# A change to a kernel

A Trainium2 kernel in raw Bass for eight cores. Each change is traced through the code before it is run; then its result is given, and at the end why.

## The inputs

From the reference program:

~~~python
kernel_name = 'mk_cond_seq_d1_seqx_r2_7b0f0c'
~~~

The reference program's inputs, by name, type and shape, before any split over the cores:

~~~text
x: float32 [2, 2048, 512]
cond_1024: float32 [2, 512]
L0_cond_ln1_w: float32 [512]
L0_cond_ln1_b: float32 [512]
L0_cond_ln2_w: float32 [512]
L0_cond_ln2_b: float32 [512]
L0_cond_ada_w: float32 [512, 3072]
L0_cond_ada_b: float32 [3072]
L0_cond_qkv_w: float32 [512, 1536]
L0_cond_qkv_b: float32 [1536]
L0_cond_proj_w: float32 [512, 512]
L0_cond_proj_b: float32 [512]
L0_cond_fc1_w: float32 [512, 2048]
L0_cond_fc1_b: float32 [2048]
L0_cond_fc2_w: float32 [2048, 512]
L0_cond_fc2_b: float32 [512]
~~~

## The kernel

This version passes the check below. Parts that the changes do not touch are left out, as marked.

~~~python
from contextlib import ExitStack
import numpy as np
import concourse.bass as bass
from concourse import mybir
F32 = mybir.dt.float32
F32R = mybir.dt.float32r
ALU = mybir.AluOpType
ACT = mybir.ActivationFunctionType
AX_X = mybir.AxisListType.X
NCORES = 8
P = 128
B, L, D = 2, 2048, 512
H, HD = 16, 32
FF = 4 * D
LN_EPS = 1e-5
KT = D // P
FT = FF // P
PER_ROW = NCORES // B
CH = L // PER_ROW
NCH = L // CH
TT = CH // P
HG = P // HD
NG = H // HG
NKT = L // P
SCALE = 1.0 / float(np.sqrt(np.float32(HD)))
NADA = 6
STACK = 3 * HD
C_COND, C_LN1W, C_LN1B, C_LN2W, C_LN2B = 0, 4, 8, 12, 16
C_ADAB = 20
C_QKVB = C_ADAB + NADA * KT
C_FC1B = C_QKVB + 3 * KT
N_COLS = C_FC1B + FT
OUT = []
# ... lines 34 to 42 left out
U = {item: u for u, item in enumerate(OUT)}
FIRST = [U[("k", c, 0)] for c in range(NCH)] + [len(OUT)]
KQ = [item for item in OUT if item[0] in "kq"]
NBANK = 3
NST = 3
MXQ = HG * TT
MX = MXQ * NCH
AHEAD = 8
TURN_AT = NKT - 2
MX_COUNTS = (HG,) * TURN_AT + (2, AHEAD - 2)
RING = 4
LAG = 2
PAIRS, QUADS = NKT // 2, NKT // 4
LAST = NG - 1
EARLY = 4
def split_terms(a_hi, a_lo, b_hi, b_lo):
    return ((a_hi, b_hi), (a_hi, b_lo), (a_lo, b_hi))
def max_use(s, k):
    return (MX + 1) * s + k
def turn_use(s):
    return (MX + 1) * s + MX
MX_INSIDE = ((0,) * 9 + (2, 3, 3), (1,) * 9 + (3,) * 3, (1,) * 9 + (3,) * 3, (2, 2, 0, 0, 5, 5, 6, 8))
def maxima_in_phase1(u):
    counts = [n for chunk in MX_INSIDE for n in chunk]
    at = sum(counts[:u])
    return [(m // MX, m % MX) for m in range(at, at + counts[u])]
HEADS = range(HG)
DVE_ADDS = {5: [("quad", 0, 0)], 7: [("quad", 0, 1)], 8: [("quad", 0, 2)], 9: [("quad", 0, 3)]}
QUADS_BY_POOL = (1,)
RUNNING = 6
DVE_ADDS_LAST = {6: [("running", 1, j) for j in HEADS], 8: [("running", 2, j) for j in HEADS],
                 9: [("pair", 3, j) for j in HEADS] + [("running", 3, j) for j in HEADS], 11: [("running", 4, j) for j in HEADS],
                 12: [("running", 5, j) for j in HEADS], 15: [("pair", 7, j) for j in HEADS]}
def dve_adds(s):
    return DVE_ADDS_LAST if s == LAST else DVE_ADDS
def maxima_in_step(s, kt):
    if kt < TURN_AT:
        return [(s + 1, k) for k in range(AHEAD + sum(MX_COUNTS[:kt]), AHEAD + sum(MX_COUNTS[:kt + 1]))] if s + 1 < NG else []
    return [(s + 2, k) for k in range(sum(MX_COUNTS[TURN_AT:kt]), sum(MX_COUNTS[TURN_AT:kt + 1]))] if s + 2 < NG else []
def tile_at(pos):
    return pos - 1
def on_dve(s, what, which):
    return any((what, which, 0) in adds for adds in dve_adds(s).values())
def by_dve(s, p):
    return on_dve(s, "pair", p)
def quad_engine(s, q):
    if on_dve(s, "quad", q):
        return "dve"
    return "pool" if s < LAST and q in QUADS_BY_POOL else None
def sum_units(s):
    if s == LAST:
        return [(0, True), (RUNNING, False), (RUNNING + 1, True)]
    units = []
    for q in range(QUADS):
        if quad_engine(s, q):
            units.append((2 * q, True))
        else:
            units += [(2 * q, False), (2 * q + 1, True)]
    return units
SUMS_AT = {0: 10, 2: 12, 4: 15, 5: NKT + 1, 6: NKT + 1, 7: NKT + 2}
SUMS_AT_LAST = {0: NKT, 6: NKT, 7: NKT}
DEN_AT, RECIP_AT, NORM_AT = 3, 6, 10
def pair_slot(s, p):
    return p % 4 if s < LAST or p == 0 else 1 + (p - 1) % 3
def all_summed(s):
    return sum(ends for a in range(s + 1) for _, ends in sum_units(a))
def sums_at(s, p):
    return (SUMS_AT_LAST if s == LAST else SUMS_AT)[p]
def overlay(nc, ctx, name, *layouts):
    made, size = {}, 0
    for layout in layouts:
        with ExitStack() as trial:
            for n, shape, dt in layout:
                made[n] = trial.enter_context(nc.sbuf_tensor(n, shape, dt))
        size = max(size, sum(int(np.prod(shape[1:])) for _, shape, _ in layout))
    ctx.enter_context(nc.sbuf_tensor(f"{name}_space", [P, size], F32))
    return made
def build(nc, ins, out):
    with ExitStack() as ctx:
        def sb(name, shape, dt=F32):
            return ctx.enter_context(nc.sbuf_tensor(name, shape, dt))
        def sem(name):
            return ctx.enter_context(nc.semaphore(name))
        k_dram = nc.dram_tensor("k_dram", [NG, 2, P, L], F32)
        q_dram = nc.dram_tensor("q_dram", [NG, 2, P, CH], F32)
        rec_dram = nc.dram_tensor("rec_dram", [HG, CH], F32)
        ident = sb("ident", [P, P])
        pick4 = sb("pick4", [P, P])
        ones = sb("ones", [P, HD])
# ... lines 132 to 145 left out
        W = [P, KT, D]
# ... lines 147 to 183 left out
        prob, pair = [r[f"prob{n}"] for n in range(RING)], [r[f"pair{n}"] for n in range(4)]
# ... lines 185 to 191 left out
        bank = [ctx.enter_context(nc.psum_tensor(f"bank{n}", [P, CH], F32)) for n in range(8)]
# ... lines 193 to 195 left out
        o_ps, den_ps = bank[6], bank[7]
# ... lines 197 to 214 left out
        zeroed, pick_zeroed, consts_set, ident_done, ones_set = sem("zeroed"), sem("pick_zeroed"), sem("consts_set"), sem("ident_done"), sem("ones_set")
# ... lines 216 to 220 left out
        stats_done, mv_done, eps_done, rstd_done = sem("stats_done"), sem("mv_done"), sem("eps_done"), sem("rstd_done")
        xn_done, turned, h32_done, hT_hi_done, hT_done = sem("xn_done"), sem("turned"), sem("h32_done"), sem("hT_hi_done"), sem("hT_done")
        out_full, hi_done = sem("out_full"), sem("hi_done")
        out_free = [sem(f"out_free{n}") for n in range(NBANK)]
        mx_full, mx_free, m16_done, mrow_done = sem("mx_full"), sem("mx_free"), sem("m16_done"), sem("mrow_done")
        s_full, exp_done, values_done, sums_done = sem("s_full"), sem("exp_done"), sem("values_done"), sem("sums_done")
        pool_pairs, dve_pairs, pool_quads, dve_quads, running_sums = sem("pool_pairs"), sem("dve_pairs"), sem("pool_quads"), sem("dve_quads"), sem("running_sums")
        o_copied, den_copied, rec_done, norm_done = sem("o_copied"), sem("den_copied"), sem("rec_done"), sem("norm_done")
        den_spread, rec_stored, rec_loaded, den_turned, rec_spread, rec_turned = sem("den_spread"), sem("rec_stored"), sem("rec_loaded"), sem("den_turned"), sem("rec_spread"), sem("rec_turned")
        wp_gated, wp_hi_done, wp_lo_done, res_biased = sem("wp_gated"), sem("wp_hi_done"), sem("wp_lo_done"), sem("res_biased")
        w1_hi_done, w1_lo_done = sem("w1_hi_done"), sem("w1_lo_done")
        w2_gated, w2_hi_done, w2_lo_done = sem("w2_gated"), sem("w2_hi_done"), sem("w2_lo_done")
        a_hi_done, a_hi_tiles, a_lo_done = sem("a_hi_done"), sem("a_hi_tiles"), sem("a_lo_done")
# ... lines 234 to 236 left out
        def freed(u):
            return out_free[u % NBANK], u // NBANK + 1
        def stored(n):
            kind, c, g = KQ[n]
            return (k_stored[g], 16 * (c + 1)) if kind == "k" else (q_stored[g], 16)
        def score_bank(n):
            m = n - HG * NKT * LAST
            return ring_ps[n % NBANK] if m < 0 else (ring_ps + mx_ps)[m % (2 * NBANK)]
        def f_bank(f):
            return bank[f - 2] if 2 <= f < EARLY else f_ps[f % 2]
        def last_in_bank(f):
            return f - EARLY if f < EARLY + 2 else f - 2
        def turn_bank(n):
            return tr_first[n] if n < TT else tr_ps[n % 2]
        def pair_added(s, p, j):
            mine = by_dve(s, p)
            before = sum(by_dve(a, b) == mine for a in range(NG) for b in range(PAIRS) if (a, b) < (s, p))
            return (dve_pairs if mine else pool_pairs), HG * before + j + 1
        def quad_added(s, q, j):
            by = quad_engine(s, q)
            before = sum(quad_engine(a, b) == by for a in range(NG) for b in range(QUADS) if (a, b) < (s, q))
            return (dve_quads if by == "dve" else pool_quads), HG * before + j + 1
        def running_added(p, j):
            return HG * (p - 1) + j + 1
        def add_pair(engine, s, p, j):
            n = PAIRS * s + p
            if s == LAST and p >= 4:
                engine.wait_ge(running_sums, running_added(p - 3, j))
            elif j == 0 and n >= 4:
                engine.wait_ge(sums_done, (n - 4) // 2 + 1)
            engine.wait_ge(exp_done, HG * (NKT * s + 2 * p + 1) + j + 1)
            engine.tensor_tensor(pair[pair_slot(s, p)][:, j, :], prob[2 * p % RING][:, j, :], prob[(2 * p + 1) % RING][:, j, :],
                                 ALU.add).then_inc(dve_pairs if by_dve(s, p) else pool_pairs, 1)
        def add_quad(engine, s, q, j):
            engine.wait_ge(*pair_added(s, 2 * q, j))
            engine.wait_ge(*pair_added(s, 2 * q + 1, j))
            even, odd = pair[2 * q % 4], pair[(2 * q + 1) % 4]
            engine.tensor_tensor(even[:, j, :], even[:, j, :], odd[:, j, :], ALU.add).then_inc(
                dve_quads if quad_engine(s, q) == "dve" else pool_quads, 1)
        def add_running(engine, s, p, j):
            if p == 1:
                engine.wait_ge(*pair_added(s, 0, j))
            else:
                engine.wait_ge(running_sums, running_added(p - 1, j))
            engine.wait_ge(*pair_added(s, p, j))
            engine.tensor_tensor(pair[0][:, j, :], pair[0][:, j, :], pair[pair_slot(s, p)][:, j, :], ALU.add).then_inc(running_sums, 1)
        x_v = ins["x"].rearrange("(t p) d -> p t d", p=P)
        out_v = out.rearrange("(t p) d -> p t d", p=P)
        block = ctx.enter_context(nc.Block())
        @block.sync
        def _(sp):
            def load_x(h):
                if h >= 2:
                    sp.wait_ge(xn_done, 2 * h - 2)
                sp.dma_start(x_in[h % 2][:, :, :], x_v[:, 2 * h:2 * h + 2, :]).then_inc(x_loaded[h % 2], 16)
            def load_ada(n):
                sp.dma_start(ada[n][:, :, :], ins["ada_w"][n].rearrange("(k p) n -> p k n", p=P)).then_inc(ada_loaded[n], 16)
            def load_wk(n):
                half = slice(2 * n, 2 * n + 2)
                sp.dma_start(w_raw[0][:, half, :], ins["qkv_w"].rearrange("(k p) n -> p k n", p=P)[:, half, D:2 * D]).then_inc(wk_loaded[n], 16)
            def stage_out(n, u):
                kind, c, g = KQ[n]
                sp.wait_ge(*freed(u))
                dst = k_dram[g, :, :, c * CH:(c + 1) * CH] if kind == "k" else q_dram[g, :, :, :]
                sp.dma_start(dst.rearrange("s p t -> p s t"), st[n % NST][:, :, :].bitcast(F32)).then_inc(stored(n)[0], 16)
            def load_k(g, c):
                sp.wait_ge(k_stored[g], 16 * (c + 1))
                for at, half in enumerate((0, 0, 1)):
                    sp.dma_start(ks[g % 2][at * HD:(at + 1) * HD, :, c * CH:(c + 1) * CH].bitcast(F32),
                                 k_dram[g, half, :, c * CH:(c + 1) * CH].rearrange("(j p) t -> p j t", p=HD)).then_inc(k_loaded[g][c], 16)
            def load_q(g):
                sp.wait_ge(q_stored[g], 16)
                for at, half in enumerate((0, 1, 0)):
                    sp.dma_start(qs[g % 3][at * HD:(at + 1) * HD, :, :].bitcast(F32),
                                 q_dram[g, half].rearrange("(j p) t -> p j t", p=HD)).then_inc(q_loaded[g], 16)
            def store_max(s):
                sp.wait_ge(mrow_done, s + 1)
                sp.dma_start(qs[s % 3][STACK:STACK + 1, :, :].bitcast(F32).rearrange("o j (q p) -> o (j q) p", p=P),
                             mrow[:, :].bitcast(F32)).then_inc(m_loaded[s], 16)
            def invert(s):
                sp.wait_ge(den_copied, s + 1)
                sp.dma_start(den_flat[:, :], rec[0:P:HD, :].rearrange("j (r q) -> j r q", r=HD)).then_inc(den_spread, 16)
                sp.wait_ge(rec_done, s + 1)
                sp.dma_start(rec_dram[:, :].rearrange("j (r q) -> (j r) q", r=HD), rec_flat[:, :]).then_inc(rec_stored, 16)
                sp.wait_ge(rec_stored, 16 * (s + 1))
                sp.dma_start(rec[:, :], rec_dram[:, None, :].to_broadcast([HG, HD, CH])).then_inc(rec_loaded, 16)
            sp.dma_start(cols[:, :], ins["cols"]).then_inc(cols_loaded, 16)
            load_x(0)
# ... lines 325 to 383 left out
            def load_w1(n):
                sp.dma_start(w1_raw[n][:, :, :], ins["fc1_w"].rearrange("(k p) n -> p k n", p=P)[:, :, n * D:(n + 1) * D]).then_inc(w1_loaded[n], 16)
            def load_w2(n):
                sp.dma_start(w2_raw[n][:, :, :], ins["fc2_w"].rearrange("(f p) n -> p f n", p=P)[:, 4 * n:4 * n + 4, :]).then_inc(w2_loaded[n], 16)
            load_w1(0)
            invert(2)
            sp.wait_ge(s_full, HG * NKT * NG)
            load_w2(0)
            sp.wait_ge(values_done, NKT * NG)
            sp.wait_ge(pool_pairs, pair_added(LAST, PAIRS - 2, HG - 1)[1])
            sp.wait_ge(dve_pairs, pair_added(LAST, PAIRS - 1, HG - 1)[1])
            for n in range(1, 4):
                load_w1(n)
                load_w2(n)
                if n == 1:
                    sp.wait_ge(norm_done, LAST + TT)
                    sp.dma_start(b2_bc[:, :], ins["fc2_b"][None, :].to_broadcast([P, D])).then_inc(b2_loaded, 16)
# ... lines 401 to 405 left out
        def _(pool):
# ... lines 407 to 409 left out
            nc.gpsimd.affine_select(out=ident[:, :], in_=ident[:, :], compare_op=ALU.not_equal, fill=1.0, base=0,
                                    pattern=[[-1, P]], channel_multiplier=1).then_inc(ident_done, 1)
            nc.gpsimd.memset(ones[:, :], 1.0).then_inc(consts_set, 1)
            def rstds(n, slot):
                pool.wait_ge(eps_done, n + 1)
                nc.gpsimd.tensor_tensor(rstd[:, slot:slot + 1], var_eps[:, slot:slot + 1], minus_half[:, :], ALU.pow).then_inc(rstd_done, 1)
# ... lines 416 to 423 left out
            nc.gpsimd.memset(ks[0][STACK:STACK + 1, :, :].bitcast(F32), 1.0).then_inc(ones_set, 1)
            pool.wait_ge(ones_set, 1)
            for n in range(TT, NKT):
                rstds(n, n % TT)
            for s in range(NG):
                for p in range(PAIRS):
                    if not by_dve(s, p):
                        for j in range(HG):
                            add_pair(pool, s, p, j)
                    if p % 2 == 1 and quad_engine(s, p // 2) == "pool":
                        for j in range(HG):
                            add_quad(pool, s, p // 2, j)
            def gate_w2(n):
                pool.wait_ge(w2_loaded[n], 16)
                nc.gpsimd.tensor_tensor(w2_raw[n][:, :, :], w2_raw[n][:, :, :], gates[:, 1:2, :].to_broadcast([P, 4, D]), ALU.mult).then_inc(w2_gated, 1)
# ... lines 439 to 447 left out
            for k in range(TT):
                pool.wait_ge(xm_done, k + 1)
                nc.gpsimd.tensor_tensor(xres[:, k, :], xres[:, k, :], b2_bc[:, :], ALU.add).then_inc(x1_biased, 1)
        @block.tensor
        def _(pe):
            def partials(dst, n, sem_):
                pe.wait_ge(ada_loaded[n], 16)
                for k in range(KT):
                    last = nc.tensor.matmul(dst[k * HD:(k + 1) * HD, :], silu_rep[:, k, :], ada[n][:, k, :], start=True, stop=True)
                last.then_inc(sem_, 1)
            def columns(dst, n, sem_):
                for m in range(KT):
                    last = nc.tensor.matmul(dst[:, m:m + 1], part[:, n % 2, m * P:(m + 1) * P], pick4[:, 0:1], start=True, stop=True)
                last.then_inc(sem_, 1)
            def transposes(n):
                pe.wait_ge(xn_done, n + 1)
                if n >= TT:
                    pe.wait_ge(h32_done, n - 1)
                for j in range(KT):
                    last = nc.tensor.transpose(turn_bank(n)[:, j, :], xn[n % 2][:, j * P:(j + 1) * P], ident[:, :])
                last.then_inc(turned, 1)
            def maximum(s, k):
                c, j, q = k // MXQ, k // TT % HG, k % TT
                if k == 0:
                    pe.wait_ge(q_loaded[s], 48)
                if j == 0 and q == 0:
                    pe.wait_ge(k_loaded[s][c], 48)
                n = max_use(s, k)
                if n >= NBANK:
                    pe.wait_ge(mx_free, n - NBANK + 1)
                nc.tensor.matmul(mx_ps[n % NBANK][:, :], qs[s % 3][0:STACK, j, q * P:(q + 1) * P],
                                 ks[s % 2][0:STACK, j, c * CH:(c + 1) * CH], start=True, stop=True).then_inc(mx_full, 1)
            def turn_max(s):
                n = turn_use(s)
                pe.wait_ge(m16_done, s + 1)
                pe.wait_ge(mx_free, n - NBANK + 1)
                nc.tensor.transpose(mx_ps[n % NBANK][0:MXQ, 0:P], m16[:, :], ident[:, :]).then_inc(mx_full, 1)
# ... lines 485 to 539 left out
            def first_outputs(u, half):
                pe.wait_ge(hT_done, 2 * half + 2)
                tok, f = slice(half * CH // 2, (half + 1) * CH // 2), slice(u * P, (u + 1) * P)
                for k in range(KT):
                    if half == 0 and u == 0 and k % 2 == 0:
                        pe.wait_ge(wk_lo_done, k // 2 + 1)
                    for n, (lhs, rhs) in enumerate(split_terms(w_hi[0][:, k, f], w_lo[0][:, k, f], hT_hi[0][:, k, tok], hT_lo[0][:, k, tok])):
                        last = nc.tensor.matmul(ring_ps[u][:, tok], lhs, rhs, start=(k == 0 and n == 0), stop=(k == KT - 1 and n == 2))
                if half == 1:
                    last.then_inc(out_full, 1)
# ... lines 550 to 562 left out
            def score(s, kt, j):
                n = HG * (NKT * s + kt) + j
                m = n - HG * NKT * LAST
                if m >= 2 * NBANK:
                    pe.wait_ge(exp_done, n - 2 * NBANK + 1)
                elif m >= NBANK:
                    pe.wait_ge(mx_free, turn_use(LAST) + 1)
# ... lines 570 to 573 left out
                else:
                    pe.wait_ge(exp_done, n - NBANK + 1)
                nc.tensor.matmul(score_bank(n)[:, :], ks[s % 2][:, j, kt * P:(kt + 1) * P], qs[s % 3][:, j, :],
                                 start=True, stop=True).then_inc(s_full, 1)
            def values(s, kt):
                if kt == 0 and s >= 1:
                    pe.wait_ge(o_copied, s)
                pe.wait_ge(exp_done, HG * (NKT * s + kt + 1))
                for j in range(HG):
                    f = slice(s * P + j * HD, s * P + (j + 1) * HD)
                    last = nc.tensor.matmul(o_ps[j * HD:(j + 1) * HD, :], vs[:, kt, f], prob[kt % RING][:, j, :],
                                            start=(kt == 0), stop=(kt == NKT - 1))
                last.then_inc(values_done, 1)
            def key_sums(s, p, ends):
                if p == 0 and s >= 1:
                    pe.wait_ge(den_copied, s)
                if s == LAST and p == 0:
                    pe.wait_ge(running_sums, running_added(RUNNING - 1, HG - 1))
                else:
                    pe.wait_ge(*(quad_added(s, p // 2, HG - 1) if quad_engine(s, p // 2) else pair_added(s, p, HG - 1)))
                for j in range(HG):
                    last = nc.tensor.matmul(den_ps[j * HD:(j + 1) * HD, :], ones[:, :], pair[pair_slot(s, p)][:, j, :],
                                            start=(p == 0), stop=((p, ends) == sum_units(s)[-1]))
                if ends:
                    last.then_inc(sums_done, 1)
            def proj(k, g):
                tok = slice(k * P, (k + 1) * P)
                for n, (lhs, rhs) in enumerate(split_terms(a_hi[:, g, tok], a_lo[:, g, tok], wp_hi[:, g, :], wp_lo[:, g, :])):
                    last = nc.tensor.matmul(proj_ps[k][:, :], lhs, rhs, start=(g == 0 and n == 0), stop=(g == LAST and n == 2))
                return last
            for s in range(NG):
                pe.wait_ge(m_loaded[s], 16)
# ... lines 606 to 610 left out
                for kt in range(NKT):
                    todo = maxima_in_step(s, kt)
                    turning = s + 1 < NG and kt == TURN_AT
                    for j in range(HG):
                        score(s, kt, j)
                        if turning and j == 2:
                            turn_max(s + 1)
                        if not turning or j == HG - 1:
                            for m in todo[len(todo) * j // HG:len(todo) * (j + 1) // HG] if not turning else todo:
                                maximum(*m)
                        if j == 0:
                            if kt >= LAG:
                                values(s, kt - LAG)
                            elif s >= 1:
                                values(s - 1, NKT - LAG + kt)
                    for p, ends in sum_units(s):
                        if sums_at(s, p) == kt:
                            key_sums(s, p, ends)
                    if s >= 1:
                        for p, ends in sum_units(s - 1):
                            if sums_at(s - 1, p) == NKT + kt:
                                key_sums(s - 1, p, ends)
            def turn_den():
                pe.wait_ge(den_copied, NG)
                for q in range(TT):
                    last = nc.tensor.transpose(den_turn[:, q, :], rec[:, q * P:(q + 1) * P], ident[:, :])
                last.then_inc(den_turned, 1)
            def turn_rec():
                pe.wait_ge(rec_spread, 1)
                for q in range(TT):
                    last = nc.tensor.transpose(rec_ps[:, q * P:(q + 1) * P], rec[:, q * P:(q + 1) * P], ident[:, :])
                last.then_inc(rec_turned, 1)
            def proj_last(k):
                pe.wait_ge(a_lo_done, LAST + k + 1)
                proj(k, LAST).then_inc(proj_full, 1)
            def turn_m(k):
                pe.wait_ge(xm_done, k + 1)
                if k == 0:
                    pe.wait_ge(o_copied, NG)
                if k >= 2:
                    pe.wait_ge(h32m_done, k - 1)
                for j in range(KT):
                    last = nc.tensor.transpose(tr_ps[k % 2][:, j, :], xm[k % 2][:, j * P:(j + 1) * P], ident[:, :])
                last.then_inc(xm_turned, 1)
            values(LAST, NKT - 2)
            values(LAST, NKT - 1)
            for p, ends in sum_units(LAST):
                if sums_at(LAST, p) >= NKT:
                    key_sums(LAST, p, ends)
            def fc1(f, half=None):
                if half is None:
                    if f % 4 == 0:
                        pe.wait_ge(w1_lo_done, f // 4 + 1)
                    pe.wait_ge(g32_done, last_in_bank(f) + 1)
                    tok = slice(0, CH)
                else:
                    tok = slice(half * CH // 2, (half + 1) * CH // 2)
                n, at = f // 4, slice(f % 4 * P, (f % 4 + 1) * P)
                for k in range(KT):
                    for m, (lhs, rhs) in enumerate(split_terms(w1_hi[n][:, k, at], w1_lo[n][:, k, at], h2_hi[:, k, tok], h2_lo[:, k, tok])):
                        last = nc.tensor.matmul(f_bank(f)[:, tok], lhs, rhs, start=(k == 0 and m == 0), stop=(k == KT - 1 and m == 2))
                if half != 0:
                    last.then_inc(f_full, 1)
# ... lines 674 to 688 left out
            def early_fc1(f):
                if f == 0:
                    pe.wait_ge(w1_lo_done, 1)
                    pe.wait_ge(norm_done, LAST + TT)
                    pe.wait_ge(h2_done, 2)
                if f >= 2:
                    pe.wait_ge(x1_done, f - 1)
                fc1(f, 0)
# ... lines 697 to 733 left out
        def _(act):
            def modulate(n):
                act.wait_ge(mod_done, 2)
                act.wait_ge(turned, n + 1)
                if n >= 2:
                    act.wait_ge(hT_done, n - 1)
                for j in range(KT):
                    last = nc.scalar.activation(h32[n % 2][:, j, :], turn_bank(n)[:, j, :], ACT.Identity,
                                                bias=mod_b[:, 0, j:j + 1], scale=mod_w[:, 0, j:j + 1])
                last.then_inc(h32_done, 1)
            act.wait_ge(cols_loaded, 16)
            nc.scalar.activation(expc[:, :], cols[:, C_COND:C_COND + KT], ACT.Exp, scale=-1.0).then_inc(expc_done, 1)
            for n in range(2):
                act.wait_ge(part_full, n + 1)
                nc.scalar.activation(part[:, n, :], mx_ps[n][:, :], ACT.Copy).then_inc(part_done, 1)
            def upper(n):
                act.wait_ge(w_loaded[n], 16)
                nc.scalar.activation(w_hi[n][:, :, :], w_raw[n][:, :, :], ACT.Copy).then_inc(w_hi_done, 1)
            def upper_k(n):
                act.wait_ge(wk_loaded[n], 16)
                nc.scalar.activation(w_hi[0][:, 2 * n:2 * n + 2, :], w_raw[0][:, 2 * n:2 * n + 2, :], ACT.Copy).then_inc(wk_hi_done[n], 1)
            upper_k(0)
# ... lines 756 to 762 left out
            for u, (kind, c, i) in enumerate(OUT):
                src = ring_ps[u % NBANK]
                if kind in "kq":
                    n = KQ.index((kind, c, i))
                    act.wait_ge(out_full, u + 1)
                    if n >= NST:
                        act.wait_ge(*stored(n - NST))
                    at = C_QKVB + (KT if kind == "k" else 0) + i
                    nc.scalar.activation(st[n % NST][:, 0, :], src[:, :], ACT.Identity, bias=cols[:, at:at + 1]).then_inc(hi_done, 1)
                elif kind == "v":
                    act.wait_ge(out_full, u + 1)
                    nc.scalar.activation(vs[:, TT * c + i, :], src[:, :], ACT.Copy).then_inc(out_free[u % NBANK], 1)
                elif kind == "part":
                    act.wait_ge(out_full, u + 1)
                    nc.scalar.activation(part[:, i % 2, :], src[:, :], ACT.Copy).then_inc(out_free[u % NBANK], 1)
                pos = u - FIRST[c]
                at = tile_at(pos)
                if c + 1 < NCH and at in (1, 3, 5, 7):
                    modulate(TT * (c + 1) + at // 2)
            def exponential(s, kt, j):
                n = NKT * s + kt
                act.wait_ge(s_full, HG * n + j + 1)
                if n >= RING:
                    act.wait_ge(values_done, n - RING + 1)
                    act.wait_ge(*pair_added((n - RING) // NKT, (n - RING) % NKT // 2, j))
                nc.scalar.activation(prob[kt % RING][:, j, :], score_bank(HG * n + j)[:, :], ACT.Exp, scale=SCALE).then_inc(exp_done, 1)
            def copy_outputs(s):
                act.wait_ge(values_done, NKT * (s + 1))
                nc.scalar.activation(aT[:, s, :], o_ps[:, :], ACT.Copy).then_inc(o_copied, 1)
            def upper1(n):
                act.wait_ge(w1_loaded[n], 16)
                if n == 1:
                    act.wait_ge(sums_done, all_summed(LAST))
                nc.scalar.activation(w1_hi[n][:, :, :], w1_raw[n][:, :, :], ACT.Copy).then_inc(w1_hi_done, 1)
            def copy_denominators(s):
                act.wait_ge(sums_done, all_summed(s))
                if s >= 1:
                    act.wait_ge(norm_done, s)
                nc.scalar.activation(rec[:, :], den_ps[:, :], ACT.Copy).then_inc(den_copied, 1)
            for s in range(NG):
                for kt in range(NKT):
# ... lines 804 to 811 left out
            def upper_a(k):
                act.wait_ge(norm_done, LAST + k + 1)
                tok, at = slice(k * P, (k + 1) * P), C_QKVB + 2 * KT + LAST
                nc.scalar.activation(a_hi[:, LAST, tok], aT[:, LAST, tok], ACT.Identity, bias=cols[:, at:at + 1]).then_inc(a_hi_tiles, 1)
            def upper2(n):
                act.wait_ge(w2_gated, n + 1)
                if n == 0:
                    act.wait_ge(values_done, NKT * NG)
                nc.scalar.activation(w2_hi[n][:, :, :], w2_raw[n][:, :, :], ACT.Copy).then_inc(w2_hi_done, 1)
            def upper_m(k):
                act.wait_ge(xm_turned, k + 1)
                if k >= 2:
                    act.wait_ge(h2_done, k - 1)
                for j in range(KT):
                    last = nc.scalar.activation(h32m[k % 2][:, j, :], tr_ps[k % 2][:, j, :], ACT.Identity,
                                                bias=mod_b[:, 1, j:j + 1], scale=mod_w[:, 1, j:j + 1])
                last.then_inc(h32m_done, 1)
                act.wait_ge(h32m_done, k + 1)
                nc.scalar.activation(h2_hi[:, :, k * P:(k + 1) * P], h32m[k % 2][:, :, :], ACT.Copy).then_inc(h2_hi_done, 1)
            upper_a(0)
# ... lines 832 to 851 left out
        def _(dve):
            def tile_stats(n, x, slot):
                nc.vector.bn_stats(stats[:, slot, :], x).then_inc(stats_done, 1)
                dve.wait_ge(stats_done, n + 1)
                nc.vector.tensor_copy(scrap[:, 0:2], cols[:, 0:2])
                nc.vector.bn_aggr(mv[:, slot, :], stats[:, slot, :]).then_inc(mv_done, 1)
                dve.wait_ge(mv_done, n + 1)
                nc.vector.tensor_scalar(var_eps[:, slot:slot + 1], mv[:, slot, 1:2], LN_EPS, None, ALU.add).then_inc(eps_done, 1)
            def x_stats(n):
                dve.wait_ge(x_loaded[n // 2 % 2], 16 * (n // 4 + 1))
                tile_stats(n, x_in[n // 2 % 2][:, n % 2, :], n % TT)
            def normalise(n):
                dve.wait_ge(rstd_done, n + 1)
                if n >= 2:
                    dve.wait_ge(turned, n - 1)
                slot = n % TT
                nc.vector.tensor_scalar(xn[n % 2][:, :], x_in[n // 2 % 2][:, n % 2, :], mv[:, slot, 0:1], rstd[:, slot:slot + 1],
                                        ALU.subtract, ALU.mult).then_inc(xn_done, 1)
            def split_h(n):
                c, tok = n // TT, slice(n % TT * P, (n % TT + 1) * P)
                dve.wait_ge(h32_done, n + 1)
                if n % TT == 0 and c >= 1:
                    dve.wait_ge(out_full, max(FIRST[max(c - 1, 0)], 1))
                nc.vector.tensor_copy(hT_hi[c % 2][:, :, tok], h32[n % 2][:, :, :]).then_inc(hT_hi_done, 1)
                dve.wait_ge(hT_hi_done, n + 1)
                nc.vector.tensor_tensor(hT_lo[c % 2][:, :, tok], h32[n % 2][:, :, :], hT_hi[c % 2][:, :, tok].bitcast(F32),
                                        ALU.subtract).then_inc(hT_done, 1)
            def lower(n):
                dve.wait_ge(w_hi_done, n)
                nc.vector.tensor_tensor(w_lo[n][:, :, :], w_raw[n][:, :, :], w_hi[n][:, :, :].bitcast(F32), ALU.subtract).then_inc(w_lo_done, 1)
            def modulation(n):
                lw, lb = ((C_LN1W, C_LN1B), (C_LN2W, C_LN2B))[n]
                scale, shift = mod[:, 2 * n + 1, :], mod[:, 2 * n, :]
                nc.vector.scalar_tensor_tensor(mod_w[:, n, :], scale, 1.0, cols[:, lw:lw + KT], ALU.add, ALU.mult).then_inc(mod_done, 1)
                nc.vector.scalar_tensor_tensor(mod_t[:, n, :], scale, 1.0, cols[:, lb:lb + KT], ALU.add, ALU.mult).then_inc(mod_tmp, 1)
                dve.wait_ge(mod_tmp, n + 1)
                nc.vector.tensor_tensor(mod_b[:, n, :], mod_t[:, n, :], shift, ALU.add).then_inc(mod_done, 1)
            def maximum(s, k):
                n = max_use(s, k)
                c, jq = k // MXQ, k % MXQ
                dve.wait_ge(mx_full, n + 1)
                nc.vector.tensor_reduce(mpart[:, jq, c:c + 1], mx_ps[n % NBANK][:, :], AX_X, ALU.max).then_inc(mx_free, 1)
            def combine(s):
                dve.wait_ge(mx_free, max_use(s, MX - 1) + 1)
                nc.vector.tensor_reduce(m16[:, :], mpart[:, :, :], AX_X, ALU.max).then_inc(m16_done, 1)
            def negate(s):
                n = turn_use(s)
                dve.wait_ge(mx_full, n + 1)
                if s >= 1:
                    dve.wait_ge(m_loaded[s - 1], 16)
                nc.vector.tensor_scalar(mrow[:, :], mx_ps[n % NBANK][0:MXQ, 0:P], -1.0, None, ALU.mult).then_inc(mrow_done, 1)
                dve.wait_ge(mrow_done, s + 1)
                nc.vector.tensor_copy(scrap[:, 0:2], cols[:, 0:2]).then_inc(mx_free, 1)
# ... lines 905 to 918 left out
            def modulation_column(n):
                dve.wait_ge(col_full, n + 1)
                nc.vector.tensor_tensor(mod[:, n, :], ring_ps[n][:, 0:KT], cols[:, C_ADAB + n * KT:C_ADAB + (n + 1) * KT], ALU.add).then_inc(col_done, 1)
                if n == 1:
                    dve.wait_ge(col_done, 2)
                    modulation(0)
# ... lines 925 to 973 left out
            def reciprocals(s):
                dve.wait_ge(den_spread, 16 * (s + 1))
                nc.vector.reciprocal(rec_flat[:, :], den_flat[:, :]).then_inc(rec_done, 1)
            def late_work():
                def gate_wp():
                    dve.wait_ge(wp_loaded, 16)
                    nc.vector.tensor_tensor(wp_raw[:, :, :], wp_raw[:, :, :], gates[:, 0:1, :].to_broadcast([P, KT, D]), ALU.mult).then_inc(wp_gated, 1)
                def gate_bias():
                    dve.wait_ge(tail_loaded, 32)
                    nc.vector.tensor_tensor(bp_bc[:, :], bp_bc[:, :], gates[:, 0, :], ALU.mult).then_inc(res_biased, 1)
                def add_bias():
                    dve.wait_ge(res_biased, 1)
                    nc.vector.tensor_tensor(xres[:, :, :], xres[:, :, :], bp_bc[:, :].rearrange("p (o d) -> p o d", o=1).to_broadcast([P, TT, D]), ALU.add).then_inc(res_biased, 1)
                def wp_upper():
                    dve.wait_ge(wp_gated, 1)
                    nc.vector.tensor_copy(wp_hi[:, :, :], wp_raw[:, :, :]).then_inc(wp_hi_done, 1)
                def wp_lower():
                    dve.wait_ge(wp_hi_done, 1)
                    nc.vector.tensor_tensor(wp_lo[:, :, :], wp_raw[:, :, :], wp_hi[:, :, :].bitcast(F32), ALU.subtract).then_inc(wp_lo_done, 1)
                def w1_upper():
                    dve.wait_ge(w1_loaded[0], 16)
                    nc.vector.tensor_copy(w1_hi[0][:, :, :], w1_raw[0][:, :, :]).then_inc(w1_hi_done, 1)
                def w1_lower():
                    dve.wait_ge(w1_hi_done, 1)
                    nc.vector.tensor_tensor(w1_lo[0][:, :, :], w1_raw[0][:, :, :], w1_hi[0][:, :, :].bitcast(F32), ALU.subtract).then_inc(w1_lo_done, 1)
                def split_a(g):
                    at = C_QKVB + 2 * KT + g
                    dve.wait_ge(norm_done, g + 1)
                    dve.wait_ge(res_biased, 2)
                    nc.vector.tensor_scalar(a_hi[:, g, :], aT[:, g, :], cols[:, at:at + 1], None, ALU.add).then_inc(a_hi_done, 1)
                    dve.wait_ge(a_hi_done, g + 1)
                    nc.vector.scalar_tensor_tensor(a_lo[:, g, :], aT[:, g, :], cols[:, at:at + 1], a_hi[:, g, :].bitcast(F32),
                                                   ALU.add, ALU.subtract).then_inc(a_lo_done, 1)
                return {4: [gate_wp, wp_upper, wp_lower], 5: [gate_bias, add_bias], 6: [w1_upper], 9: [w1_lower, lambda: split_a(0)],
                        14: [lambda: split_a(1)], 15: [lambda: split_a(2)]}
            late = late_work()
            for s in range(NG):
                for kt in range(NKT):
                    if s + 1 < NG and kt == TURN_AT:
                        combine(s + 1)
                        negate(s + 1)
                    for m in maxima_in_step(s, kt):
                        maximum(*m)
                    for what, which, j in dve_adds(s).get(kt, ()):
                        {"pair": add_pair, "quad": add_quad, "running": add_running}[what](dve, s, which, j)
                    if s >= 1:
                        if kt == RECIP_AT:
                            reciprocals(s - 1)
                        if kt == NORM_AT:
                            dve.wait_ge(rec_loaded, 16 * s)
                            dve.wait_ge(o_copied, s)
# ... lines 1025 to 1028 left out
            def normalise_a(k):
                tok = slice(k * P, (k + 1) * P)
                nc.vector.tensor_tensor(aT[:, LAST, tok], aT[:, LAST, tok], rec_ps[:, tok], ALU.mult).then_inc(norm_done, 1)
            def lower_a(k):
                tok, at = slice(k * P, (k + 1) * P), C_QKVB + 2 * KT + LAST
                dve.wait_ge(a_hi_tiles, k + 1)
                nc.vector.scalar_tensor_tensor(a_lo[:, LAST, tok], aT[:, LAST, tok], cols[:, at:at + 1], a_hi[:, LAST, tok].bitcast(F32),
                                               ALU.add, ALU.subtract).then_inc(a_lo_done, 1)
            def residual(k):
                dve.wait_ge(proj_full, k + 1)
                dve.wait_ge(res_biased, 2)
                nc.vector.tensor_tensor(xres[:, k, :], proj_ps[k][:, :], xres[:, k, :], ALU.add).then_inc(x1_done, 1)
                dve.wait_ge(x1_done, k + 1)
                tile_stats(NKT + k, xres[:, k, :], k)
            def normalise_m(k):
                dve.wait_ge(rstd_done, NKT + k + 1)
                if k >= 2:
                    dve.wait_ge(xm_turned, k - 1)
                nc.vector.tensor_scalar(xm[k % 2][:, :], xres[:, k, :], mv[:, k, 0:1], rstd[:, k:k + 1], ALU.subtract, ALU.mult).then_inc(xm_done, 1)
            def split_m(k):
                tok = slice(k * P, (k + 1) * P)
                dve.wait_ge(h2_hi_done, k + 1)
                nc.vector.tensor_tensor(h2_lo[:, :, tok], h32m[k % 2][:, :, :], h2_hi[:, :, tok].bitcast(F32), ALU.subtract).then_inc(h2_done, 1)
# ... lines 1052 to 1055 left out
            nc.vector.tensor_copy(rec[:, :].rearrange("p (n r) -> p n r", r=HD),
                                  rec_flat[:, :].rearrange("p (n o) -> p n o", o=1).to_broadcast([P, TT * HG, HD])).then_inc(rec_spread, 1)
            dve.wait_ge(rec_turned, 1)
            dve.wait_ge(o_copied, NG)
            def lower2(n):
                dve.wait_ge(w2_hi_done, n + 1)
                nc.vector.tensor_tensor(w2_lo[n][:, :, :], w2_raw[n][:, :, :], w2_hi[n][:, :, :].bitcast(F32), ALU.subtract).then_inc(w2_lo_done, 1)
            def lower1(n):
                dve.wait_ge(w1_hi_done, n + 1)
                nc.vector.tensor_tensor(w1_lo[n][:, :, :], w1_raw[n][:, :, :], w1_hi[n][:, :, :].bitcast(F32), ALU.subtract).then_inc(w1_lo_done, 1)
            def quarter2(k):
                dve.wait_ge(w2_hi_done, 1)
                done = nc.vector.tensor_tensor(w2_lo[0][:, k, :], w2_raw[0][:, k, :], w2_hi[0][:, k, :].bitcast(F32), ALU.subtract)
                if k == KT - 1:
                    done.then_inc(w2_lo_done, 1)
            def quarter1(k):
                dve.wait_ge(w1_hi_done, 2)
                done = nc.vector.tensor_tensor(w1_lo[1][:, k, :], w1_raw[1][:, k, :], w1_hi[1][:, k, :].bitcast(F32), ALU.subtract)
                if k == KT - 1:
                    done.then_inc(w1_lo_done, 1)
# ... lines 1076 to 1118 left out
_COLUMNS = ("ln1_w", "ln1_b", "ln2_w", "ln2_b", "ada_b", "qkv_b", "fc1_b")
_WHOLE = ("qkv_w", "ada_b", "proj_w", "proj_b", "fc1_w", "fc2_w", "fc2_b")
def build_program(nc, shapes):
    ins = {name: nc.dram_tensor(f"in_{name}", shape, F32, kind="ExternalInput").ap() for name, shape in shapes.items()}
    out = nc.dram_tensor("out_0", (CH, D), F32, kind="ExternalOutput").ap()
    build(nc, ins, out)
# ... lines 1125 to 1132 left out
    for core in range(NCORES):
# ... lines 1134 to 1146 left out
~~~

## The check

Each version is built for the chip and then run in the instruction-level simulator with its race detector on. The run must end, and the outputs must be finite and agree with the reference within bounds. A version can fail by a data race, a semaphore race, a deadlock, NaN or inf, wrong values, a read of memory that it has not written, or a refusal by the build. The simulator fills memory that was never written with NaN and refuses most reads of bytes that still belong to an earlier tile. The race detector takes semaphore waits and drains, with what follows from them, as order. Queue order serves between TensorE's matmuls and transposes, except in the row-tile case below; on another engine it does not order a compute instruction's write after an earlier compute instruction's read, whatever the distance. It also counts as data races, when nothing orders them, two engines on one PSUM bank and 32-partition quadrant, reads included; two matmuls from different row tiles of one tiling mode into one bank and quadrant; and two Pool instructions in which different Q7 cores both read or both write the same 16 partitions, the cores being counted from each operand's start partition. A wait on an engine's compute instruction covers its earlier compute instructions. Most reads of SBUF or PSUM bytes last written under another tensor's name are refused, padding included.

## Change 1, to the kernel above

~~~diff
--- before.py
+++ after.py
@@ -69,12 +69,13 @@
 HEADS = range(HG)
 DVE_ADDS = {5: [("quad", 0, 0)], 7: [("quad", 0, 1)], 8: [("quad", 0, 2)], 9: [("quad", 0, 3)]}
 QUADS_BY_POOL = (1,)
-RUNNING = 6
-DVE_ADDS_LAST = {6: [("running", 1, j) for j in HEADS], 8: [("running", 2, j) for j in HEADS],
-                 9: [("pair", 3, j) for j in HEADS] + [("running", 3, j) for j in HEADS], 11: [("running", 4, j) for j in HEADS],
-                 12: [("running", 5, j) for j in HEADS], 15: [("pair", 7, j) for j in HEADS]}
+LAST_PAIRS = (0, 2, 4, 5)
+LAST_PAIR_AT = {0: 6, 2: 10, 4: 14, 5: 16}
+FIRST_DIRECT = 2
+def paired(s, p):
+    return s < LAST or p in LAST_PAIRS
 def dve_adds(s):
-    return DVE_ADDS_LAST if s == LAST else DVE_ADDS
+    return {} if s == LAST else DVE_ADDS
 def maxima_in_step(s, kt):
     if kt < TURN_AT:
         return [(s + 1, k) for k in range(AHEAD + sum(MX_COUNTS[:kt]), AHEAD + sum(MX_COUNTS[:kt + 1]))] if s + 1 < NG else []
@@ -90,8 +91,6 @@
         return "dve"
     return "pool" if s < LAST and q in QUADS_BY_POOL else None
 def sum_units(s):
-    if s == LAST:
-        return [(0, True), (RUNNING, False), (RUNNING + 1, True)]
     units = []
     for q in range(QUADS):
         if quad_engine(s, q):
@@ -100,14 +99,11 @@
             units += [(2 * q, False), (2 * q + 1, True)]
     return units
 SUMS_AT = {0: 10, 2: 12, 4: 15, 5: NKT + 1, 6: NKT + 1, 7: NKT + 2}
-SUMS_AT_LAST = {0: NKT, 6: NKT, 7: NKT}
 DEN_AT, RECIP_AT, NORM_AT = 3, 6, 10
 def pair_slot(s, p):
-    return p % 4 if s < LAST or p == 0 else 1 + (p - 1) % 3
+    return p % 4 if s < LAST else LAST_PAIRS.index(p)
 def all_summed(s):
-    return sum(ends for a in range(s + 1) for _, ends in sum_units(a))
-def sums_at(s, p):
-    return (SUMS_AT_LAST if s == LAST else SUMS_AT)[p]
+    return QUADS * (s + 1) if s < LAST else QUADS * LAST + 1
 def overlay(nc, ctx, name, *layouts):
     made, size = {}, 0
     for layout in layouts:
@@ -224,7 +220,7 @@
         out_free = [sem(f"out_free{n}") for n in range(NBANK)]
         mx_full, mx_free, m16_done, mrow_done = sem("mx_full"), sem("mx_free"), sem("m16_done"), sem("mrow_done")
         s_full, exp_done, values_done, sums_done = sem("s_full"), sem("exp_done"), sem("values_done"), sem("sums_done")
-        pool_pairs, dve_pairs, pool_quads, dve_quads, running_sums = sem("pool_pairs"), sem("dve_pairs"), sem("pool_quads"), sem("dve_quads"), sem("running_sums")
+        pool_pairs, dve_pairs, pool_quads, dve_quads = sem("pool_pairs"), sem("dve_pairs"), sem("pool_quads"), sem("dve_quads")
         o_copied, den_copied, rec_done, norm_done = sem("o_copied"), sem("den_copied"), sem("rec_done"), sem("norm_done")
         den_spread, rec_stored, rec_loaded, den_turned, rec_spread, rec_turned = sem("den_spread"), sem("rec_stored"), sem("rec_loaded"), sem("den_turned"), sem("rec_spread"), sem("rec_turned")
         wp_gated, wp_hi_done, wp_lo_done, res_biased = sem("wp_gated"), sem("wp_hi_done"), sem("wp_lo_done"), sem("res_biased")
@@ -250,19 +246,15 @@
             return tr_first[n] if n < TT else tr_ps[n % 2]
         def pair_added(s, p, j):
             mine = by_dve(s, p)
-            before = sum(by_dve(a, b) == mine for a in range(NG) for b in range(PAIRS) if (a, b) < (s, p))
+            before = sum(paired(a, b) and by_dve(a, b) == mine for a in range(NG) for b in range(PAIRS) if (a, b) < (s, p))
             return (dve_pairs if mine else pool_pairs), HG * before + j + 1
         def quad_added(s, q, j):
             by = quad_engine(s, q)
             before = sum(quad_engine(a, b) == by for a in range(NG) for b in range(QUADS) if (a, b) < (s, q))
             return (dve_quads if by == "dve" else pool_quads), HG * before + j + 1
-        def running_added(p, j):
-            return HG * (p - 1) + j + 1
         def add_pair(engine, s, p, j):
-            n = PAIRS * s + p
-            if s == LAST and p >= 4:
-                engine.wait_ge(running_sums, running_added(p - 3, j))
-            elif j == 0 and n >= 4:
+            n = PAIRS * s + pair_slot(s, p) if s == LAST else PAIRS * s + p
+            if j == 0 and n >= 4:
                 engine.wait_ge(sums_done, (n - 4) // 2 + 1)
             engine.wait_ge(exp_done, HG * (NKT * s + 2 * p + 1) + j + 1)
             engine.tensor_tensor(pair[pair_slot(s, p)][:, j, :], prob[2 * p % RING][:, j, :], prob[(2 * p + 1) % RING][:, j, :],
@@ -273,13 +265,6 @@
             even, odd = pair[2 * q % 4], pair[(2 * q + 1) % 4]
             engine.tensor_tensor(even[:, j, :], even[:, j, :], odd[:, j, :], ALU.add).then_inc(
                 dve_quads if quad_engine(s, q) == "dve" else pool_quads, 1)
-        def add_running(engine, s, p, j):
-            if p == 1:
-                engine.wait_ge(*pair_added(s, 0, j))
-            else:
-                engine.wait_ge(running_sums, running_added(p - 1, j))
-            engine.wait_ge(*pair_added(s, p, j))
-            engine.tensor_tensor(pair[0][:, j, :], pair[0][:, j, :], pair[pair_slot(s, p)][:, j, :], ALU.add).then_inc(running_sums, 1)
         x_v = ins["x"].rearrange("(t p) d -> p t d", p=P)
         out_v = out.rearrange("(t p) d -> p t d", p=P)
         block = ctx.enter_context(nc.Block())
@@ -390,8 +375,7 @@
             sp.wait_ge(s_full, HG * NKT * NG)
             load_w2(0)
             sp.wait_ge(values_done, NKT * NG)
-            sp.wait_ge(pool_pairs, pair_added(LAST, PAIRS - 2, HG - 1)[1])
-            sp.wait_ge(dve_pairs, pair_added(LAST, PAIRS - 1, HG - 1)[1])
+            sp.wait_ge(*pair_added(LAST, LAST_PAIRS[-1], HG - 1))
             for n in range(1, 4):
                 load_w1(n)
                 load_w2(n)
@@ -427,7 +411,7 @@
                 rstds(n, n % TT)
             for s in range(NG):
                 for p in range(PAIRS):
-                    if not by_dve(s, p):
+                    if paired(s, p) and not by_dve(s, p):
                         for j in range(HG):
                             add_pair(pool, s, p, j)
                     if p % 2 == 1 and quad_engine(s, p // 2) == "pool":
@@ -587,15 +571,28 @@
             def key_sums(s, p, ends):
                 if p == 0 and s >= 1:
                     pe.wait_ge(den_copied, s)
-                if s == LAST and p == 0:
-                    pe.wait_ge(running_sums, running_added(RUNNING - 1, HG - 1))
+                if s == LAST:
+                    pe.wait_ge(*pair_added(s, p, HG - 1))
                 else:
                     pe.wait_ge(*(quad_added(s, p // 2, HG - 1) if quad_engine(s, p // 2) else pair_added(s, p, HG - 1)))
                 for j in range(HG):
                     last = nc.tensor.matmul(den_ps[j * HD:(j + 1) * HD, :], ones[:, :], pair[pair_slot(s, p)][:, j, :],
-                                            start=(p == 0), stop=((p, ends) == sum_units(s)[-1]))
+                                            start=(s < LAST and p == 0), stop=(s < LAST and (p, ends) == sum_units(s)[-1]))
                 if ends:
                     last.then_inc(sums_done, 1)
+            def direct_sums(kt):
+                if kt == FIRST_DIRECT:
+                    pe.wait_ge(den_copied, LAST)
+                for j in range(HG):
+                    last = nc.tensor.matmul(den_ps[j * HD:(j + 1) * HD, :], ones[:, :], prob[kt % RING][:, j, :],
+                                            start=(kt == FIRST_DIRECT), stop=(kt == NKT - 1))
+                if kt == NKT - 1:
+                    last.then_inc(sums_done, 1)
+            def values_last(kt):
+                pe.wait_ge(exp_done, HG * (NKT * LAST + kt + 1))
+                if not paired(LAST, kt // 2):
+                    direct_sums(kt)
+                values(LAST, kt)
             def proj(k, g):
                 tok = slice(k * P, (k + 1) * P)
                 for n, (lhs, rhs) in enumerate(split_terms(a_hi[:, g, tok], a_lo[:, g, tok], wp_hi[:, g, :], wp_lo[:, g, :])):
@@ -619,16 +616,22 @@
                             for m in todo[len(todo) * j // HG:len(todo) * (j + 1) // HG] if not turning else todo:
                                 maximum(*m)
                         if j == 0:
-                            if kt >= LAG:
+                            if kt >= LAG and s == LAST:
+                                values_last(kt - LAG)
+                                for p in LAST_PAIRS:
+                                    if LAST_PAIR_AT[p] == kt:
+                                        key_sums(s, p, False)
+                            elif kt >= LAG:
                                 values(s, kt - LAG)
                             elif s >= 1:
                                 values(s - 1, NKT - LAG + kt)
-                    for p, ends in sum_units(s):
-                        if sums_at(s, p) == kt:
-                            key_sums(s, p, ends)
+                    if s < LAST:
+                        for p, ends in sum_units(s):
+                            if SUMS_AT[p] == kt:
+                                key_sums(s, p, ends)
                     if s >= 1:
                         for p, ends in sum_units(s - 1):
-                            if sums_at(s - 1, p) == NKT + kt:
+                            if SUMS_AT[p] == NKT + kt:
                                 key_sums(s - 1, p, ends)
             def turn_den():
                 pe.wait_ge(den_copied, NG)
@@ -652,11 +655,9 @@
                 for j in range(KT):
                     last = nc.tensor.transpose(tr_ps[k % 2][:, j, :], xm[k % 2][:, j * P:(j + 1) * P], ident[:, :])
                 last.then_inc(xm_turned, 1)
-            values(LAST, NKT - 2)
-            values(LAST, NKT - 1)
-            for p, ends in sum_units(LAST):
-                if sums_at(LAST, p) >= NKT:
-                    key_sums(LAST, p, ends)
+            values_last(NKT - 2)
+            key_sums(LAST, LAST_PAIRS[-1], False)
+            values_last(NKT - 1)
             def fc1(f, half=None):
                 if half is None:
                     if f % 4 == 0:
@@ -784,7 +785,8 @@
                 act.wait_ge(s_full, HG * n + j + 1)
                 if n >= RING:
                     act.wait_ge(values_done, n - RING + 1)
-                    act.wait_ge(*pair_added((n - RING) // NKT, (n - RING) % NKT // 2, j))
+                    if paired((n - RING) // NKT, (n - RING) % NKT // 2):
+                        act.wait_ge(*pair_added((n - RING) // NKT, (n - RING) % NKT // 2, j))
                 nc.scalar.activation(prob[kt % RING][:, j, :], score_bank(HG * n + j)[:, :], ACT.Exp, scale=SCALE).then_inc(exp_done, 1)
             def copy_outputs(s):
                 act.wait_ge(values_done, NKT * (s + 1))
@@ -1015,7 +1017,7 @@
                     for m in maxima_in_step(s, kt):
                         maximum(*m)
                     for what, which, j in dve_adds(s).get(kt, ()):
-                        {"pair": add_pair, "quad": add_quad, "running": add_running}[what](dve, s, which, j)
+                        {"pair": add_pair, "quad": add_quad}[what](dve, s, which, j)
                     if s >= 1:
                         if kt == RECIP_AT:
                             reciprocals(s - 1)
~~~

### Trace

1. The diff in order.
 - Constants: the `running` adds go. `LAST_PAIRS = (0, 2, 4, 5)`, `LAST_PAIR_AT`, `FIRST_DIRECT` and `paired` arrive, and `dve_adds(LAST)` is empty.
 - `sum_units`, `pair_slot`, `all_summed`: new slots for step 3 and a new total of `sums_done`.
 - Semaphore `running_sums` and `add_running` go. `pair_added` and `add_pair` count only paired entries.
 - SP: one `pool_pairs` wait before w1/w2 loads 1 to 3.
 - Pool loop: skips unpaired pairs.
 - PE: `key_sums` flags, plus new `direct_sums` and `values_last` on `den_ps` (bank 7) and `prob`. The loop and the tail are reordered.
 - ACT `exponential`: conditional pair wait. DVE dispatch table: `running` goes.

2. Constants: NG=4, LAST=3, HG=4, NKT=16, PAIRS=8, QUADS=4, RING=4. Coverage of the key sum in step 3: pairs 0, 2, 4, 5 hold kt 0,1,4,5,8,9,10,11. The direct tiles are those with `not paired(LAST, kt // 2)`: kt 2,3,6,7,12,13,14,15. Together they make 16 tiles, each once. `key_sums` runs for p=0 at kt 6, p=2 at 10 and p=4 at 14. `LAST_PAIR_AT[5]` is 16, which the loop never reaches, but the tail calls `key_sums(LAST, LAST_PAIRS[-1], False)`. All four pairs are summed once.

3. Does a `start` come too late and erase a term? PE at kt=4, j=0 runs `values_last(2)`, hence `direct_sums(2)` with start=True for j=0..3, each into its own 32-partition quadrant. The first `key_sums(3,0)` is at kt=6, after `values_last(4)`. By the Trainium skill's PSUM page, `first_mm` clears bits over bank times written quadrants, and later matmuls without it accumulate. One start per quadrant comes first, and everything later adds. The previous group's last unit is `key_sums(2,7)`, at kt = 2, before the start. The stop falls on kt=15, whose `direct_sums(15)` follows `key_sums(3,5)` in the tail. The group is well formed.

4. Can the start hit bank 7 while ACT still reads step 2's denominators? `direct_sums(2)` has `pe.wait_ge(den_copied, LAST)`, value 3, the copy for s=2. That copy waits `sums_done` 12, reached by `key_sums(2,7)` at PE kt=2, and `norm_done` 2 from DVE step 2. ACT's call site is left out; DEN_AT=3 puts it at kt 3. Nothing it needs lies after PE's kt=4, so neither a collision nor a cycle forms.

5. `sums_done` totals: `sum_units(s)` for s<3 gives (0,T),(2,T),(4,F),(5,T),(6,F),(7,T), four ends per step, so 12. In step 3, `key_sums` passes False each time and `direct_sums(15)` increments once, reaching 13. `all_summed(LAST)` = 4*3+1 = 13, and `all_summed(2)` = 12. They match.

6. Pair slots in step 3: p 0,2,4,5 go to slots 0,1,2,3. n = 24..27, and the waits would be (20)//2+1=11, 11, 12, 12. Increment 11 ends pairs 4 and 5 of s=2 (slots 0,1). Increment 12 ends pairs 6 and 7 (slots 2,3). Each slot is written once in step 3, so there is no second overwrite. The j>0 adds follow the j=0 wait on the same Pool queue.

7. `pair_added` numbers: no "pair" entry remains in any `dve_adds`, so all go to `pool_pairs`. Steps 0 to 2 give 24*4=96, and step 3 reaches 100, 104, 108, 112. Pool's loop guard `paired(s, p) and not by_dve(s, p)` issues exactly these in that order. `dve_pairs` is never waited on in printed lines. The quad branch for LAST is None, so no quad add is issued.

8. `prob` reuse: is a direct read protected from the exponential four tiles later? `exponential(3, kt)` waits `values_done, n - RING + 1`. `values_last` issues `direct_sums(kt)` before `values(LAST, kt)`, whose last matmul increments `values_done`. The TensorE page says matmuls start and complete in program order, so the increment covers the direct reads. For kt 6, reusing kt 2, the pair wait is skipped and Pool does not read that tile. For kt 4, reusing kt 0, `paired` is true and the wait is 97+j. For n=48..51 the reused tile belongs to step 2, where `paired` is true. The read-after-write side has `exp_done` 4*(48+kt+1) at the top of `values_last`.

9. Deadlock: exp(3,4) needs pair(3,0), which needs `sums_done` 11, issued at PE kt=1. PE at kt=6 waits 100, which needs exp of kt 1. At kt=10 it waits 104 (exp kt 5), and at kt=14 it waits 108 (exp kt 9). The tail waits 112 (exp kt 11). Pool's pair 4 needs `sums_done` 12, from PE kt=2. Each wait looks backwards. For kt 0 and 1 of LAST the branch falls to `values(2, 14+kt)`, as before.

10. Operands: `direct_sums` uses `ones` [128,32] and `prob` [128,512] per j, out [32,512] F32, one bank. Prob's declaration is left out, but `add_pair` reads it without a bitcast, whereas F32R tensors such as `w_hi` are bitcast on VectorE reads. That fits F32 for `prob` and `pair` alike, with F32 `ones`. Partitions 0..127 are used on the K side, so no second row tile arises.

11. Overlays after the loop. `sums_done` 13 now comes before `values(LAST,15)`, whereas the old last increment came after it. Can `upper1(1)` write over `pair` too early? It first waits `w1_loaded[1]`, and SP issues that load after `values_done` 64. That value covers all direct sums, values and, now, `key_sums(3,5)`. Pool's reads are covered by 112. `upper2(0)` waits `values_done` 64 itself, which stands behind PE's wait for 112. The early increment is harmless here.

12. DVE loses its step-3 exponential waits. Could `w1_upper` at kt 6 or `w1_lower` at 9 write onto the earlier steps' query buffers too early? `w1_upper` still waits `w1_loaded[0]`. `reciprocals(2)` at kt 6 waits `den_spread` 48, behind `den_copied` 3 and `sums_done` 12, so PE is already past all step-2 scores. The call site of the late work is left out, but the printed order places `reciprocals` ahead of it. Buffers live in step 3 stay live until its end in both versions, so the lost waits never freed them. The kt 4 and 5 work preceded the removed adds anyway.

13. Weighing: no count, slot or flag disagrees. The riskiest new access is `direct_sums` reading `prob` while ACT recycles the ring; the `values_done` increment issued behind it closes it. The bank 7 start is closed by `den_copied` 3. What stays uncertain is hidden layout and the operand dtype. The forecast is a pass.

Verdict before the run: it passes the check (chance of passing: 87 in 100).

### Result

The version passed the check. It also gave the right result on a Trainium2 chip.

## Why change 1 passed

A near version failed with a data race:

~~~text
PsumBankConflict: PSUM bank conflict (core 0): Activation READ(bank7) and the earlier PE WRITE(bank7) both use PSUM bank 7, partitions 0-31, and nothing orders them: the earlier instruction is PE instruction #1304 and engine Activation is only synchronized with PE instructions through #1300.
Prior Instruction I-2603 :  PE Matmult wait:S[exp_done]>=204 out=[dt.float32@bank7_set:[[512, 32], [1, 512]]] in=[dt.float32@prob2_set:[[2048, 128], [1, 512]], dt.float32@ones_set:[[32, 128], [1, 32]]] start_tensor_calc=False stop_tensor_calc=False tile_size=(128, 32) tile_position=(0, 0) 
[cut]
~~~

From that version to this one:

~~~diff
--- before.py
+++ after.py
@@ -72,4 +72,5 @@
 LAST_PAIRS = (0, 2, 4, 5)
 LAST_PAIR_AT = {0: 6, 2: 10, 4: 14, 5: 16}
+FIRST_DIRECT = 2
 def paired(s, p):
     return s < LAST or p in LAST_PAIRS
@@ -577,11 +578,13 @@
                 for j in range(HG):
                     last = nc.tensor.matmul(den_ps[j * HD:(j + 1) * HD, :], ones[:, :], pair[pair_slot(s, p)][:, j, :],
-                                            start=(p == 0), stop=(s < LAST and (p, ends) == sum_units(s)[-1]))
+                                            start=(s < LAST and p == 0), stop=(s < LAST and (p, ends) == sum_units(s)[-1]))
                 if ends:
                     last.then_inc(sums_done, 1)
             def direct_sums(kt):
+                if kt == FIRST_DIRECT:
+                    pe.wait_ge(den_copied, LAST)
                 for j in range(HG):
                     last = nc.tensor.matmul(den_ps[j * HD:(j + 1) * HD, :], ones[:, :], prob[kt % RING][:, j, :],
-                                            start=False, stop=(kt == NKT - 1))
+                                            start=(kt == FIRST_DIRECT), stop=(kt == NKT - 1))
                 if kt == NKT - 1:
                     last.then_inc(sums_done, 1)
~~~

The weak spot is bank 7, where a new accumulation group starts earlier than before. The first PE write of step `LAST`'s own group in `den_ps` is `direct_sums(2)`, reached at kt 4 through `values_last(kt - LAG)`; step 2's last units end at kt 2. The first `key_sums(LAST, 0, False)`, with its own `den_copied` wait, comes only at kt 6. ACT must first have read step 2's denominators in `copy_denominators(2)`. `if kt == FIRST_DIRECT: pe.wait_ge(den_copied, LAST)` asks for 3, the count that this copy produces.

The near version lacked this wait. Its message names a PE matmul with `wait:S[exp_done]>=204`, reading `prob2` and `ones` into partitions 0-31 of bank 7. Since 4*(48+2+1)=204, it is the j=0 matmul of `direct_sums(2)`. The cut message does not print the Activation read. Among the printed lines only `copy_denominators` reads `den_ps` on ACT; the copy for step 3 waits for `sums_done` 13, which lies behind this matmul, so the unordered read is `copy_denominators(2)`. The check's text and the message give the rule: two engines on one PSUM bank and quadrant must be ordered, reads included. The PSUM page calls this a real collision.

The flags changed too. By the PSUM page, `first_mm` clears the written bits. The near version's `start=(p == 0)` at kt 6 would then discard tiles 2 and 3, and its `start=False` for tile 2 would add onto step 2's sums (not run as a value fault). In step `LAST` this version starts only at `FIRST_DIRECT`. The `prob` ring holds because `direct_sums(kt)` precedes the `values_done` increment.

The trace in hindsight. The forecast was right. Step 4 decided it, with step 3 for the start flag; both name the lines in which the near version differs. Recounted: waits 11, 11, 12, 12 for slots 0 to 3; `pool_pairs` 96, then 100, 104, 108, 112; `sums_done` 12, then 13; `den_spread` 48. Step 10 inferred the operand dtype from a missing bitcast; the near version's message prints `dt.float32` for both `prob2` and `ones`. Step 4 took the call site of `copy_denominators` from `DEN_AT`, and steps 11 and 12 leaned on left-out layout and call sites. The pass shows no fault there in the simulator, and the chip run gave the right result, without showing those lines.

To carry over. When a change lets another function make the first write of a PSUM accumulation group, check that both the wait for the previous group's reader and the sole `start=True` per quadrant move to that first write.
